# A change to a kernel

A Trainium2 kernel in raw Bass. Each change is traced through the code before it is run; then its result is given, and at the end why.

## The inputs

The reference program's inputs, by name, type and shape:

~~~text
x: float32 [64, 512, 512]
ctx_1024: float32 [64, 77, 512]
L0_xattn_Wq: float32 [512, 16, 32]
L0_xattn_Wk: float32 [512, 4, 32]
L0_xattn_Wv: float32 [512, 4, 32]
L0_xattn_Wo: float32 [32, 512]
L0_ffn_weight: float32 [512, 512]
L0_ffn_bias: float32 [512]
~~~

## The kernel

This version passes the check below. Parts that the changes do not touch are left out, as marked.

~~~python
from contextlib import ExitStack
import numpy as np
import concourse.bass as bass
from concourse import mybir
B, S, E = 64, 512, 512
CTX = 77
HEADS, GROUPS, D = 4, 4, 32
HD = HEADS * D
P = 128
EC = E // P
TPB = S // P
NP_ = B * TPB // 2
NT = B * TPB
SC = HEADS * CTX
VC = D + 2
HALF = P // 2
CHUNKS = 5
STARTS = [min(c * P, 2 * SC - P) for c in range(CHUNKS)]
FIRST_HEAD, HEADS_OF = (0, 1, 3, 4, 5), (3, 3, 2, 3, 3)
CROWS = B * CTX
CT = CROWS // P
CLAST = CROWS - CT * P
XS = 4
UN = 2 * XS
GRP = NP_ // UN
KEPT = 16
KEPT_TURNS = KEPT // XS
SLOTS = KEPT + XS
RING = SLOTS // XS
assert (B - KEPT) % KEPT == 0
ZEROED = 8
BR = 9
KFIRST = 8
CRING = 12
ORING = 8
WC = 2 * HD + HEADS
WQ_SUM, WQ_MEAN, WQ_CENTRE = 9, 14, 16
FW_SUM, FW_MEAN, FW_CUT, FW_TERN = 13, 19, 21, 22
BIAS_ROWS = 17
FW_T = FW_TERN + 4
KV_AHEAD = (14, 20)
X_AHEAD = (28, 32, 35, 38)
PROJ, ROPE, SCORE, VALUE, HEAD, RESID, STAT, RSTD = range(8)
BACK = RSTD - SCORE
FEW = 4
EPS = 1e-5
MAGIC = float(12582912 + 0x6600)
HALF_OFFSET = 1536.0
ROPE_BASE = 10000.0
def segments():
    out = []
    for c, start in enumerate(STARTS):
        for n in range(2 * HEADS):
            lo, hi = max(c * P, CTX * n), min(c * P + P, CTX * (n + 1))
            if lo < hi:
                assert FIRST_HEAD[c] <= n < FIRST_HEAD[c] + HEADS_OF[c]
                out.append((c, lo - start, hi - lo, n - FIRST_HEAD[c], n % HEADS, lo - CTX * n))
    return out
def build(nc, x, ctx_in, wq, wk, wv, wo, fw, fb, ident_d, qcos_d, qsin_d, kcos_d, ksin_d, out):
    F32, F32R = mybir.dt.float32, mybir.dt.float32r
    F16, BF16 = mybir.dt.float16, mybir.dt.bfloat16
    ALU, ACT, AX = mybir.AluOpType, mybir.ActivationFunctionType, mybir.AxisListType
    SEGS = segments()
    K_DMAS, V_DMAS = HEADS, len(SEGS)
# ... lines 65 to 68 left out
    with stack:
        def sb(name, shape, dt=F32):
            return stack.enter_context(nc.sbuf_tensor(name, shape, dt))
        def sem(name):
            return stack.enter_context(nc.semaphore(name))
        k_scr = nc.dram_tensor("k_scr", (P, CROWS), F32, kind="Internal").ap()
        v_scr = nc.dram_tensor("v_scr", (CROWS, HEADS, VC), F32, kind="Internal").ap()
        v_pairs = v_scr.rearrange("(c n a) h d -> c a n h d", n=2, a=CTX)
        with nc.sbuf_tensor("wkv_parts", [P, 2, EC, WC], F32R) as wkv_r, \
                nc.sbuf_tensor("cT_parts", [P, 2, 2, EC, P], F32R) as cT_parts:
            pass
        PARTS = 2 * EC * WC + 2 * 2 * EC * P
        x1_sb = sb("x1_sb", [P, SLOTS * TPB * E])
        x_sb = x1_sb[:, KEPT * TPB * E:].rearrange("p (k t e) -> p k t e", k=XS, t=TPB)
        with nc.sbuf_tensor("qm_sb", [P, 2, 2, E], F32) as qm_sb, \
                nc.sbuf_tensor("q16T_sb", [P, 2 * TPB, EC, P], F16) as q16T_sb, \
                nc.sbuf_tensor("u_sb", [P, 2, TPB, E], F32) as u_sb:
# ... lines 86 to 109 left out
        ve_sb = sb("ve_sb", [P, 2, 2, 2])
        rs_flat = sb("rs_sb", [P, (NP_ + BACK) * 4])
        rs_sb = rs_flat[:, :].rearrange("p (j t n) -> p j t n", t=2, n=2)
        mx_sb = sb("mx_sb", [P, 2, 2, HEADS // 2])
# ... lines 114 to 120 left out
        ident = sb("ident", [P, P])
        ident16 = sb("ident16", [P, P], F16)
        ones_sb = sb("ones_sb", [P, P])
        wT = sb("wT", [P, EC, E], F16)
        bones = sb("bones", [P, P], BF16)
        brow = sb("brow", [P, E], BF16)
# ... lines 127 to 129 left out
        def early(*shape):
            n = int(np.prod(shape))
            v = x1_sb[:, at[0]:at[0] + n]
            at[0] += n
            names = "abcd"[:len(shape)]
            return v.rearrange(f"p ({' '.join(names)}) -> p {' '.join(names)}",
                               **{k: s for k, s in zip(names, shape)})
# ... lines 137 to 165 left out
        xT_ps, y_ps, sc_ps, pT_ps = (
            stack.enter_context(nc.psum_tensor(n, [P, 2, 512], F32)) for n in ("xT_ps", "y_ps", "sc_ps", "pT_ps"))
        bank = [ps[:, n, :] for ps in (xT_ps, y_ps, sc_ps, pT_ps) for n in range(2)]
        def rows_of(ps, at0, n):
            return ps[:, :, at0:at0 + n * HALF].rearrange("p h (c r) -> p c h r", c=n)
        def scores():
            return sc_ps[:, :, 0:SC].rearrange("p n (h a) -> p n h a", a=CTX)
# ... lines 173 to 196 left out
        rs_ready = sem("rs_ready")
        xT_done, xT_copied, q_done, q_copied = (
            sem(n) for n in ("xT_done", "xT_copied", "q_done", "q_copied"))
        rope_mul, qr_ready, qT_done, qT_copied = (
            sem(n) for n in ("rope_mul", "qr_ready", "qT_done", "qT_copied"))
        sc_done, mx_ready, sub_done, exp_done_t = (
            sem(n) for n in ("sc_done", "mx_ready", "sub_done", "exp_done_t"))
        pT_done, pT_copied, pv_done, pv_copied = (
            sem(n) for n in ("pT_done", "pT_copied", "pv_done", "pv_copied"))
        rinv_ready, o_part, o_ready, os_ready, wq_mean, wq_centred = (
            sem(n) for n in ("rinv_ready", "o_part", "o_ready", "os_ready", "wq_mean", "wq_centred"))
        wq_summed = sem("wq_summed")
        oT_done, oT_copied, y_done, added_t, sq_done, amax_done = (
            sem(n) for n in ("oT_done", "oT_copied", "y_done", "added_t", "sq_done", "amax_done"))
        bn_step, mv_ready, mean_ready = sem("bn_step"), sem("mv_ready"), sem("mean_ready")
        most_scaled = sem("most_scaled")
        mid, var_ready, scale_T, scale_row, scale_B, scale_ready, bias_ready = (
            sem(n) for n in ("mid", "var_ready", "scale_T", "scale_row", "scale_B",
                             "scale_ready", "bias_ready"))
        quant_01, quant_23, qT2_done, qT2_copied, ffn_half, ffn_done, mean_added, sum_done_t = (
            sem(n) for n in ("quant_01", "quant_23", "qT2_done", "qT2_copied", "ffn_half", "ffn_done", "mean_added", "sum_done_t"))
        def at_least(eng, s, n):
            if isinstance(n, int) and n <= 0:
                return
            eng.wait_ge(s, n)
        def steps(eng, step):
            for k in range(UN):
                step(k, k, 0)
            with eng.Fori(1, GRP) as g:
                for k in range(UN):
                    step(g * UN + k, k, g)
            step(NP_, 0, GRP)
        def late(j):
            return j, j % UN, j // UN
        def stage(i, k, g, lag):
            if isinstance(i, int) and not 0 <= i - lag < NP_:
                return None
            return i - lag, (k - lag) % UN, g + (k - lag) // UN
        def x1_at(kj, gj, t=None):
            off = (gj % KEPT_TURNS) * (UN * 2 * E) + kj * 2 * E
            if t is None:
                return x1_sb[:, bass.ds(off, 2 * E)]
            return x1_sb[:, bass.ds(off + t * E, E)]
        def x1_turn(g, k):
            return (g % RING) * (XS * TPB * E) + k * TPB * E
        def stat_of(a, j, t, back):
            return a[:, bass.ds((j - KEPT if back else j + B - KEPT) * TPB + t, 1)]
        def rs2_of(j, t, back):
            return rs_flat[:, bass.ds(((j - KEPT if back else j + B - KEPT) * TPB + t) * 2 + 4 * BACK + 1, 1)]
        def wv_cols(part):
            return wkv_r[:, part, :, HD:WC].rearrange("p c (h d) -> p c h d", h=HEADS)
        def wv_part(part):
            return wv_cols(part)[:, :, :, 0:D]
        def wv_mean(part):
            return wv_cols(part)[:, :, :, D]
        block = stack.enter_context(nc.Block())
        @block.sync
        def _(sp):
# ... lines 255 to 268 left out
            def x_load(b):
                for n in range(2):
                    sp.dma_start(x_sb[:, b, 2 * n:2 * n + 2, :], xv[b, :, 2 * n:2 * n + 2, :])\
                      .then_inc(x_in[2 * b + n], 16)
            def k_step(c, n, heads):
                for h in heads:
                    sp.dma_start(k_blk[D * h:D * h + D, n, :, CTX * (h % 2):CTX * (h % 2) + CTX],
                                 k_scr[D * h:D * h + D, bass.ds(c * (2 * CTX), 2 * CTX)]
                                 .rearrange("d (n a) -> d n a", n=2)).then_inc(k_in[n], 16)
            def v_step(c, n, segs):
                for w, r, rows, m, h, a in segs:
                    sp.dma_start(v_blk[r:r + rows, n, w, :, m, :],
                                 v_pairs[bass.ds(c, 1), a:a + rows, :, h, :].rearrange("c a n d -> (c a) n d"))\
                      .then_inc(v_in[n], 16)
            def k_fetch(c, n, heads):
                sp.wait_ge(sc_done, 4 * c - 4)
                k_step(c, n, heads)
            def v_fetch(c, n, segs):
                sp.wait_ge(pv_done, 4 * c - 4)
                v_step(c, n, segs)
# ... lines 289 to 329 left out
            for k in range(XS):
                sp.sem_inc(x1_out[k], 16 * KEPT_TURNS)
            def batch_step(b, k, g, store=True):
                for n in range(2):
                    at_least(sp, added_t, 4 * (b - XS) + 2 * n + 2)
                    sp.dma_start(x_sb[:, k, 2 * n:2 * n + 2, :].rearrange("p t e -> p (t e)"),
                                 xv[bass.ds(b, 1), :, 2 * n:2 * n + 2, :].rearrange("b p t e -> p (b t e)"))\
                      .then_inc(x_in[2 * k + n], 16)
                if store:
                    store_x1(b - XS, k, g - 1)
            def store_x1(b, k, g):
                sp.dma_start(ov[bass.ds(b, 1)].rearrange("b p t e -> p (b t e)"),
                             x1_sb[:, bass.ds((g % KEPT_TURNS) * (XS * TPB * E) + k * TPB * E, TPB * E)])\
                  .then_inc(x1_out[k], 16)
            def kv_fetch(b, k, g):
                c, n = g * (XS // 2) + k // 2, k // 2
                if k % 2 == 0:
                    v_fetch(c, n, SEGS[:6])
                    k_fetch(c, n, (2, 3))
                else:
                    v_step(c, n, SEGS[6:])
                    if not isinstance(b, int) or b + 1 < B:
                        k_fetch(c + 1, 1 - n, (0, 1))
# ... lines 353 to 360 left out
            def result_out(g, k, b):
                sp.wait_ge(sum_done_t, (g * XS + k) * TPB + TPB)
                sp.dma_start(ov[bass.ds(b, 1)].rearrange("b p t e -> p (b t e)"),
                             x1_sb[:, bass.ds(x1_turn(g, k), TPB * E)]).then_inc(y_out[k], 16)
            def x1_back(g, k):
                sp.wait_ge(y_out[k], (g - RING) * 16 + 16)
                sp.dma_start(x1_sb[:, bass.ds(x1_turn(g, k), TPB * E)],
                             ov[bass.ds(g * XS + k - KEPT, 1)].rearrange("b p t e -> p (b t e)"))\
                  .then_inc(x1_in[k], 16)
            for k in range(XS):
                sp.wait_ge(x1_out[k], 16 * KEPT_TURNS + 16 * ((B - KEPT) // XS))
            def two_out(g, k, first):
                for n in range(2):
                    result_out(g, k + n, (g * XS + k + n) - KEPT + (B if first else 0))
            def two_back(j, n):
                for m in range(2):
                    x1_back(j + (n + m) // XS, (n + m) % XS)
# ... lines 378 to 381 left out
            for j in range(0, KEPT, 2):
                two_out(j // XS, j % XS, True)
                n = j - 2 + SLOTS
                if j >= 2:
                    two_back(n // XS, n % XS)
            FULL = (B - SLOTS + 2) // XS
# ... lines 388 to 399 left out
        def _(pool):
# ... lines 401 to 409 left out
            def swapped(ap):
                return ap.rearrange("p (a b) -> p a b", b=2)[:, :, ::-1]
# ... lines 412 to 430 left out
            def turned(j, kj, table, dst):
                half = slice(2 * (kj % 2), 2 * (kj % 2) + 2)
                pool.tensor_tensor(dst[:, :].rearrange("p (t h d) -> p t h d", t=2, h=HEADS),
                                   q_sb[:, :].rearrange("p (t h d) -> p t h d", t=2, h=HEADS),
                                   table[:, half, :].unsqueeze(2).broadcast_to([P, 2, HEADS, D]),
                                   ALU.mult).then_inc(rope_mul, 1)
            def rope_first(j, kj, gj):
                at_least(pool, qr_ready, j)
                pool.wait_ge(q_copied, j + 1)
                turned(j, kj, qcos, qa_sb)
            def rope_sum(j, kj, gj):
                at_least(pool, qT_done, j)
                pool.wait_ge(rope_mul, 2 * j + 2)
                pool.tensor_tensor(qr_sb[:, :].rearrange("p (a b) -> p a b", b=2),
                                   qa_sb[:, :].rearrange("p (a b) -> p a b", b=2),
                                   swapped(qb_sb[:, :]), ALU.add).then_inc(qr_ready, 1)
            def var_eps(js, ks, at, score, rstd):
                if score:
                    pool.wait_ge(mv_ready, 2 * score[0] + 2)
                if rstd:
                    pool.wait_ge(sq_done, 2 * rstd[0] + 2)
                pool.tensor_tensor(ve_sb[:, ks % 2, :, at], mv_sb[:, ks, :, 1:3][:, :, at], eps_sb[:, :, at],
                                   ALU.add).then_inc(var_ready, 1)
            def root(js, ks, at):
                pool.wait_ge(var_ready, js + 1)
                pool.tensor_tensor(rs_sb[:, bass.ds(js, 1), :, at].rearrange("p a t n -> p (a t) n"),
                                   ve_sb[:, ks % 2, :, at], mhalf[:, :, at], ALU.pow).then_inc(rs_ready, 1)
            def head_parts(j, kj, gj):
                pool.wait_ge(rinv_ready, j + 1)
                pool.tensor_tensor(pw_sb[:, :, :, :].rearrange("p t h d -> p (t h) d"),
                                   pv_sb[:, :, :, 0:D + 1].rearrange("p t h d -> p (t h) d"),
                                   rinv_sb[:, :, :].rearrange("p t h -> p (t h)").unsqueeze(2)
                                   .broadcast_to([P, 2 * HEADS, D + 1]), ALU.mult).then_inc(o_part, 1)
            def head_pairs(j, kj, gj):
                pool.wait_ge(o_part, 2 * j + 1)
                pool.tensor_tensor(pw2_sb[:, :, :, :], pw_sb[:, :, 0:2, :], pw_sb[:, :, 2:4, :],
                                   ALU.add).then_inc(o_part, 1)
            def head_sum(j, kj, gj):
                at_least(pool, oT_done, j)
                pool.wait_ge(o_part, 2 * j + 2)
                pool.tensor_tensor(o_sb[:, :, :], pw2_sb[:, :, 0, :], pw2_sb[:, :, 1, :],
                                   ALU.add).then_inc(o_ready, 1)
                pool.tensor_tensor(os_sb[:, :, 0, :], pw2_sb[:, :, 0, 0:D], pw2_sb[:, :, 1, 0:D],
                                   ALU.add).then_inc(o_ready, 1)
            def head_mean(j, kj, gj):
                pool.wait_ge(o_ready, 2 * j + 1)
                pool.tensor_tensor(mean1[:, bass.ds(2 * j, 2)], o_sb[:, :, D], mv_sb[:, kj, :, 0],
                                   ALU.add).then_inc(mean_ready, 1)
            def head_low(j, kj, gj):
                pool.wait_ge(o_ready, 2 * j + 2)
                pool.tensor_tensor(os_sb[:, :, 1, :], o_sb[:, :, 0:D], os_sb[:, :, 0, :].bitcast(F32),
                                   ALU.subtract).then_inc(os_ready, 1)
# ... lines 483 to 504 left out
            steps(pool, step)
            last = NP_ - 1
            at = slice(0, 2)
            var_eps(last, last % UN, at, late(last), late(last - BACK))
# ... lines 509 to 515 left out
            at = slice(1, 2)
            for js in range(NP_, NP_ + BACK):
                if js == NP_ + BACK - FEW:
                    pool.wait_ge(amax_done, NP_ - FEW)
                    pool.wait_ge(rs_ready, js)
                    most = amax[:, 0:NT - 2 * FEW].rearrange("p (a t) -> p a t", t=2)
                    pool.tensor_tensor(most, most, rs_sb[:, BACK:NP_ + BACK - FEW, :, 1],
                                       ALU.mult).then_inc(most_scaled, 1)
                var_eps(js, js % UN, at, None, late(js - BACK))
                root(js, js % UN, at)
        @block.scalar
        def _(act):
# ... lines 528 to 532 left out
            def ctx_step(j, m, rows=P):
                act.wait_ge(cT_done, j + 1)
                at_least(act, kv_done, j - 1)
                act.activation(cT_r[m][:, 0, :, 0:rows],
                               bank[m][:, :].rearrange("p (c r) -> p c r", c=EC)[:, :, 0:rows],
                               ACT.Copy).then_inc(cT_copied, 1)
            def ctx_late(j, rows=P):
                m, n = j % 2, j % ORING
                act.wait_ge(kv_done, j + 1)
                at_least(act, k_mul, 2 * (j - 1))
                act.activation(ks_sb[0:rows, m, :], bank[2 + m][0:rows, 0:HD], ACT.Copy).then_inc(k_copied, 1)
                at_least(act, v_out[n], 16 * (j // ORING))
                act.activation(v_sb[0:rows, n, :, 0:D + 1],
                               bank[2 + m][0:rows, HD:WC].rearrange("p (h d) -> p h d", h=HEADS),
                               ACT.Copy).then_inc(v_copied, 1)
            def keys_out(j, rows=P):
                m, n = j % 2, j % ORING
                act.wait_ge(kT_done, j + 1)
                at_least(act, k_out[n], 16 * (j // ORING))
                act.activation(kT_sb[:, n, 0:rows], bank[4 + m][:, 0:rows], ACT.Copy, scale=D ** -0.5)\
                   .then_inc(kT_copied, 1)
            ctx_step(0, 0)
            for j in range(CT + 3):
# ... lines 556 to 562 left out
                if (j - FW_T) % 3 == 0 and 0 <= o < EC:
                    act.wait_ge(fT_done, o + 1)
                    act.activation(wT[:, :, o * P:(o + 1) * P],
                                   bank[6 + o % 2][:, 0:E // 2].bitcast(F16).rearrange("p (c r) -> p c r", c=EC),
                                   ACT.Copy).then_inc(fT_copied, 1)
            def values_copy(j, kj, gj):
                act.wait_ge(pv_done, j + 1)
                at_least(act, o_part, 2 * j)
                act.activation(pv_sb[:, :, :, :].rearrange("p t h d -> p (t h d)"),
                               bank[6][:, 0:2 * HEADS * VC], ACT.Copy).then_inc(pv_copied, 1)
            def queries_copy(j, kj, gj, resid):
                act.wait_ge(qT_done, j + 1)
                if resid:
                    act.wait_ge(oT_done, resid[0] + 1)
                at_least(act, sc_done, j)
                act.activation(qT_sb[:, :].rearrange("p (c h r) -> p c h r", c=2, h=2), rows_of(sc_ps, SC, 2),
                               ACT.Copy).then_inc(qT_copied, 1)
            def heads_copy(j, kj, gj, src):
                act.wait_ge(oT_done, j + 1)
                at_least(act, y_done, j)
                act.activation(oT_sb[:, :].rearrange("p (c h r) -> p c h r", c=1, h=2), src,
                               ACT.Copy).then_inc(oT_copied, 1)
            def square(j, kj, gj, t):
                act.wait_ge(added_t, 2 * j + t + 1)
                at_least(act, sq_done, 2 * j + t)
                act.activation(sq_sb[:, :], x1_at(kj, gj, t), ACT.Square, scale=E ** -0.5,
                               accum_out=mv_sb[:, (kj + BACK) % UN, t, 2:3]).then_inc(sq_done, 1)
            def weights_copy(j, kj, gj):
                act.wait_ge(pT_done, j + 1)
                at_least(act, pv_done, j)
                act.activation(pT_sb[:, :, :].rearrange("p c (h r) -> p c h r", h=2),
                               rows_of(pT_ps, 0, CHUNKS), ACT.Copy).then_inc(pT_copied, 1)
            def exponential(j, kj, gj):
                act.wait_ge(rs_ready, j + 1)
                act.wait_ge(sub_done, j + 1)
                for t in range(2):
                    act.activation(e_sb[:, t, :], e_sb[:, t, :], ACT.Exp,
                                   scale=rs_sb[:, bass.ds(j, 1), t, 0]).then_inc(exp_done_t, 1)
            def step(i, k, g):
# ... lines 602 to 608 left out
                if proj:
# ... lines 610 to 612 left out
                    act.activation(xT_sb[:, :, :, :].rearrange("p t c (h r) -> p (t c) h r", h=2),
                                   rows_of(xT_ps, 0, 2 * EC), ACT.Copy).then_inc(xT_copied, 1)
                    if isinstance(j, int) and j == 0:
                        keys_out(CT - 1)
# ... lines 617 to 625 left out
                if proj:
                    j, kj, gj = proj
                    act.wait_ge(q_done, j + 1)
                    at_least(act, rope_mul, 2 * j)
                    act.activation(q_sb[:, :], bank[0][:, 0:2 * HD], ACT.Copy).then_inc(q_copied, 1)
            steps(act, step)
            last = NP_ - 1
            turned = rows_of(xT_ps, 0, 1)
            values_copy(*late(last - 2))
            queries_copy(*late(last), None)
# ... lines 636 to 650 left out
            for j in (last - 1, last):
                square(*late(j), 0)
                square(*late(j), 1)
            act.wait_ge(scale_ready, 1)
            act.wait_ge(mean_ready, NP_)
            def quantise(g, k, back, ts=(0, 1)):
                j = g * XS + k
                if back:
                    act.wait_ge(x1_in[k], (g - KEPT_TURNS) * 16 + 16)
                at_least(act, qT2_done, 2 * j - 1)
                for t in ts:
                    act.activation(qm_sb[:, 0, t, :], x1_sb[:, bass.ds(x1_turn(g, k) + t * E, E)], ACT.Copy,
                                   bias=MAGIC, scale=rs2_of(j, t, back)).then_inc(quant_01, 1)
            def quantise_2(g, k, back):
                j = g * XS + k
                at_least(act, qT2_done, 2 * j)
                act.activation(qm_sb[:, 1, 0, :], x1_sb[:, bass.ds(x1_turn(g, k) + 2 * E, E)], ACT.Copy,
                               bias=MAGIC, scale=rs2_of(j, 2, back)).then_inc(quant_23, 1)
            def add_mean(g, k, ts, back):
                j = g * XS + k
                for t in ts:
                    at_least(act, sum_done_t, 4 * (j - 2) + t + 1)
                    act.activation(u_sb[:, k % 2, t, :], x1_sb[:, bass.ds(x1_turn(g, k) + t * E, E)], ACT.Identity,
                                   bias=stat_of(mean1, j, t, back)).then_inc(mean_added, 1)
            def turn(g, k, back):
                j = g * XS + k
                left = B - j if isinstance(j, int) else B
                mean_back = not isinstance(j, int) or j + 1 >= KEPT
                if left > 2:
                    quantise(g + (k + 2) // XS, (k + 2) % XS, back)
                if left > 1:
                    add_mean(g + (k + 1) // XS, (k + 1) % XS, (0, 1), mean_back)
                if left > 2:
                    quantise_2(g + (k + 2) // XS, (k + 2) % XS, back)
                if left > 1:
                    add_mean(g + (k + 1) // XS, (k + 1) % XS, (2, 3), mean_back)
# ... lines 687 to 693 left out
            with act.Fori(KEPT_TURNS, B // XS - 1) as g:
                for k in range(XS):
                    turn(g, k, True)
            for j in range(B - XS, B):
                turn(j // XS, j % XS, True)
        @block.vector
        def _(dve):
            done = [0]
            def then(ins):
                done[0] += 1
                ins.then_inc(prep, 1)
                dve.wait_ge(prep, done[0])
            def low_ctx(j, m, rows=P):
                dve.wait_ge(cT_copied, j + 1)
                dve.tensor_tensor(cT_r[m][:, 1, :, 0:rows],
                                  bank[m][:, :].rearrange("p (c r) -> p c r", c=EC)[:, :, 0:rows],
                                  cT_r[m][:, 0, :, 0:rows].bitcast(F32), ALU.subtract).then_inc(clo_ready, 1)
            dve.wait_ge(wo_in, 16)
# ... lines 712 to 715 left out
            dve.wait_ge(fsum_done, 1)
            then(dve.tensor_copy(wbar[:, :], bank[6][:, 0:D]))
            dve.wait_ge(wkv_in, 32)
            then(dve.tensor_tensor(wvw, wv_raw, wbar[:, :].unsqueeze(1).unsqueeze(1).broadcast_to([P, EC, HEADS, D]),
# ... lines 720 to 737 left out
            for j in range(CT + 3):
# ... lines 739 to 747 left out
                if FW_SUM <= j < FW_SUM + EC:
                    c = j - FW_SUM
                    dve.wait_ge(fw_in, 16 * EC)
                    then(dve.tensor_reduce(fsum4[:, c:c + 1], fw_sb[:, c, :], AX.X, ALU.add,
                                           apply_absolute_value=True))
                    if c == EC - 1:
                        dve.tensor_reduce(cols[:, 0:1], fsum4, AX.X, ALU.add).then_inc(fsum_ready, 1)
                if j == WQ_CENTRE:
                    dve.wait_ge(wq_mean, 1)
                    then(dve.tensor_scalar(wq_m[:, :], bank[6][:, 0:HD], 1.0 / E, None, ALU.mult))
                    dve.tensor_tensor(wqs[:, :, :], wqs[:, :, :], wq_m[:, :].unsqueeze(1).broadcast_to([P, EC, HD]),
                                      ALU.subtract).then_inc(wq_centred, 1)
# ... lines 760 to 778 left out
                if j == FW_CUT:
                    dve.wait_ge(fsum_done, 2)
                    then(dve.tensor_scalar(cols[:, 1:2], bank[6][:, HD:HD + 1], 1.0 / (E * E), None, ALU.mult))
                    dve.tensor_scalar(cols[:, 2:3], cols[:, 1:2], 0.5, None, ALU.mult).then_inc(prep, 1)
                    done[0] += 1
                    then(dve.tensor_scalar(cols[:, 3:4], cols[:, 1:2], -0.5, None, ALU.mult))
                    then(dve.tensor_copy(ident16[:, :], ident[:, :]))
                o, part = (j - FW_TERN) // 3, (j - FW_TERN) % 3
                if 0 <= o < EC:
# ... lines 788 to 793 left out
            def inverse(j, kj, gj):
                dve.wait_ge(pv_copied, j + 1)
                dve.reciprocal(rinv_sb[:, :, :], pv_sb[:, :, :, D + 1]).then_inc(rinv_ready, 1)
            def largest_score(j, kj, gj):
                at_least(dve, pT_done, j)
                dve.wait_ge(sc_done, j + 1)
                dve.tensor_reduce(mx_sb[:, :, :, :].rearrange("p n t h -> p n (t h)"), scores(),
                                  AX.X, ALU.max).then_inc(mx_ready, 1)
            def below_largest(j, kj, gj):
                dve.wait_ge(mx_ready, j + 1)
                dve.tensor_tensor(e_sb[:, :, :].rearrange("p t (n h a) -> p n t h a", n=2, a=CTX),
                                  scores().rearrange("p n (t h) a -> p n t h a", t=2),
                                  mx_sb[:, :, :, :].unsqueeze(4).broadcast_to([P, 2, 2, HEADS // 2, CTX]),
                                  ALU.subtract).then_inc(sub_done, 1)
            def add_rows(j, kj, gj, ps=y_ps):
                if kj % 2 == 0:
                    dve.wait_ge(x1_out[kj // 2], gj * 16 + 16)
                for t in range(2):
                    dve.wait_ge(y_done, j + 1)
                    dve.scalar_tensor_tensor(out=x1_at(kj, gj, t), in0=x_sb[:, kj // 2, 2 * (kj % 2) + t, :],
                                             scalar=mv_sb[:, kj, t, 0:1], in1=ps[:, t, :],
                                             op0=ALU.subtract, op1=ALU.add).then_inc(added_t, 1)
            def largest_row(j, kj, gj):
                dve.wait_ge(added_t, 2 * j + 2)
                dve.tensor_reduce(amax[:, bass.ds(2 * j, 2)],
                                  x1_at(kj, gj).rearrange("p (t e) -> p t e", t=2), AX.X, ALU.max,
                                  apply_absolute_value=True).then_inc(amax_done, 1)
            def step(i, k, g):
                proj, rope, score, value, head, resid, stat, rstd = (stage(i, k, g, lag) for lag in range(RSTD + 1))
# ... lines 823 to 844 left out
            steps(dve, step)
            last = NP_ - 1
            inverse(*late(last - 2))
            largest_score(*late(last))
# ... lines 849 to 861 left out
            def mids(ins):
                done[0] += 1
                ins.then_inc(mid, 1)
                dve.wait_ge(mid, done[0])
            dve.wait_ge(amax_done, NP_)
            dve.wait_ge(rs_ready, NP_ + BACK)
            rs2_all = rs_sb[:, BACK:NP_ + BACK, :, 1]
            mids(dve.tensor_tensor(amax[:, NT - 2 * FEW:].rearrange("p (a t) -> p a t", t=2),
                                   amax[:, NT - 2 * FEW:].rearrange("p (a t) -> p a t", t=2),
                                   rs_sb[:, NP_ + BACK - FEW:NP_ + BACK, :, 1], ALU.mult))
            dve.wait_ge(most_scaled, 1)
            dve.tensor_reduce(cols[:, 2:3], amax[:, :], AX.X, ALU.max).then_inc(scale_T, 1)
            dve.wait_ge(scale_row, 1)
            dve.tensor_reduce(row_sb[0:1, 0:1], bank[0][0:1, 0:P], AX.X, ALU.max).then_inc(scale_B, 1)
            dve.wait_ge(scale_row, 2)
            mids(dve.tensor_scalar(cols[:, 4:5], bank[1][:, 0:1], 1.0 / 127.0, None, ALU.mult))
            dve.tensor_tensor(cols[:, 6:7], cols[:, 1:2], cols[:, 4:5], ALU.mult).then_inc(mid, 1)
            done[0] += 1
            mids(dve.reciprocal(cols[:, 5:6], cols[:, 4:5]))
            dve.tensor_scalar(cols[:, 6:7], cols[:, 6:7], 1e-30, None, ALU.max).then_inc(mid, 1)
            done[0] += 1
            dve.tensor_scalar(rs2_all, rs2_all, cols[:, 5:6], None, ALU.mult).then_inc(scale_ready, 1)
            dve.wait_ge(mid, done[0])
            def bias_rows():
# ... lines 886 to 899 left out
            def unoffset(j, m, par):
                dve.wait_ge(qT2_done, 2 * j + m + 1)
                ps = (xT_ps, y_ps)[m]
                dve.tensor_scalar(q16T_sb[:, 4 * par + 2 * m:4 * par + 2 * m + 2, :, :].rearrange("p t c (n r) -> p (t c) n r", n=2),
                                  ps[:, :, 0:E // 2].bitcast(F16).rearrange("p n (b r) -> p b n r", r=HALF),
                                  -HALF_OFFSET, None, ALU.add).then_inc(qT2_copied, 1)
            def add(g, k, t):
                j = g * XS + k
                dve.wait_ge(mean_added, 4 * j + t + 1)
                if t % 2 == 0:
                    dve.wait_ge(ffn_done, 2 * j + t // 2 + 1)
                dve.scalar_tensor_tensor(out=x1_sb[:, bass.ds(x1_turn(g, k) + t * E, E)], in0=bank[4 + t][:, :],
                                         scalar=cols[:, 6:7], in1=u_sb[:, k % 2, t, :], op0=ALU.mult,
                                         op1=ALU.add).then_inc(sum_done_t, 1)
            def quantise(g, k, back, t=3):
                j = g * XS + k
                if back:
                    dve.wait_ge(x1_in[k], (g - KEPT_TURNS) * 16 + 16)
                at_least(dve, qT2_done, 2 * j)
                dve.tensor_scalar(qm_sb[:, t // 2, 1, :], x1_sb[:, bass.ds(x1_turn(g, k) + t * E, E)],
                                  rs2_of(j, t, back), MAGIC, ALU.mult, ALU.add)\
                   .then_inc(quant_23 if t == 3 else quant_01, 1)
            def turn(g, k, back):
                j = g * XS + k
                left = B - j if isinstance(j, int) else B
                for m in range(2):
                    if left > 1:
                        unoffset(j + 1, m, (k + 1) % 2)
                    if m == 1 and left > 2:
                        quantise(g + (k + 2) // XS, (k + 2) % XS, back)
                    for t in range(2):
                        add(g, k, 2 * m + t)
            dve.wait_ge(scale_ready, 1)
            quantise(0, 0, False, 1)
            quantise(0, 0, False)
            unoffset(0, 0, 0)
            bias_rows()
            unoffset(0, 1, 0)
            quantise(0, 1, False)
            for j in range(KEPT):
                turn(j // XS, j % XS, j + 2 >= KEPT)
            with dve.Fori(KEPT_TURNS, B // XS - 1) as g:
                for k in range(XS):
                    turn(g, k, True)
            for j in range(B - XS, B):
                turn(j // XS, j % XS, True)
        @block.tensor
        def _(pe):
            pe.wait_ge(ident_in, 16)
            def ctx_T(j, rows=P):
                n = j % CRING
                pe.wait_ge(c_in[n], j // CRING * 16 + 16)
                at_least(pe, clo_ready, j - 1)
                for c in range(EC):
                    last = pe.transpose(bank[j % 2][:, c * P:c * P + rows],
                                        ctx_sb[0:rows, n, c * P:(c + 1) * P], ident[0:rows, 0:rows])
                last.then_inc(cT_done, 1)
            def ctx_kv(j, n, rows=P):
                m = n % 2
                at_least(pe, v_copied, j - 1)
                pe.wait_ge(clo_ready, j + 1)
                for n, (a, b) in enumerate(((0, 1), (1, 0), (0, 0))):
                    for c in range(EC):
                        last = pe.matmul(bank[2 + m][0:rows, 0:WC], cT_r[m][:, a, c, 0:rows], wkv_r[:, b, c, :],
                                         start=n == 0 and c == 0, stop=n == 2 and c == EC - 1)
                last.then_inc(kv_done, 1)
            def ctx_kT(j, n, rows=P):
                m = n % 2
                pe.wait_ge(kr_ready, j + 1)
                at_least(pe, kT_copied, j - 1)
                pe.transpose(bank[4 + m][:, 0:rows], kr_sb[0:rows, m, :], ident[0:rows, 0:rows])\
                  .then_inc(kT_done, 1)
            ctx_T(0)
            pe.wait_ge(zeroed, ZEROED)
            pe.wait_ge(wo_ready, 1)
            pe.matmul(bank[6][:, 0:D], ones_sb[0:D, :], wo_t[0:D, 0:D], start=True, stop=True).then_inc(fsum_done, 1)
            ctx_T(1)
            pe.wait_ge(whi_ready, 2)
            pe.wait_ge(wlo_ready, 2)
            pe.wait_ge(wvb_ready, 1)
            for j in range(CT + 3):
                if j <= CT:
                    ctx_kv(j, j % 4, P if j < CT else CLAST)
                if j + 2 <= CT:
                    ctx_T(j + 2, P if j + 2 < CT else CLAST)
                if 0 <= j - 2 < CT - 1:
                    ctx_kT(j - 2, j % 4)
                if j == WQ_MEAN:
                    pe.wait_ge(wq_summed, 1)
                    for c in range(EC):
                        last = pe.matmul(bank[6][:, 0:HD], ones_sb[:, :], wqs[:, c, :], start=c == 0, stop=c == EC - 1)
                    last.then_inc(wq_mean, 1)
                elif j == FW_MEAN:
                    pe.wait_ge(fsum_ready, 1)
                    pe.matmul(bank[6][:, HD:HD + 1], ones_sb[:, :], cols[:, 0:1], start=True, stop=True)\
                      .then_inc(fsum_done, 1)
                o = (j - FW_T) // 3
                if (j - FW_T) % 3 == 0 and 0 <= o < EC:
                    pe.wait_ge(f_tern, o + 1)
                    if o >= 2:
                        pe.wait_ge(fT_copied, o - 1)
                    for c in range(EC):
                        last = pe.transpose(bank[6 + o % 2][:, c * P // 2:(c + 1) * P // 2].bitcast(F16),
                                            w16[:, o, c * P:(c + 1) * P], ident16[:, :])
                    last.then_inc(fT_done, 1)
            pe.wait_ge(wq_centred, 1)
            pe.wait_ge(clo_ready, CT + 1)
            qr_count, o_count, q_count, exp_count = (
                pe.alloc_register(n) for n in ("qr_count", "o_count", "q_count", "exp_count"))
            pe.reg_mov(qr_count, UN - SCORE + 1)
            pe.reg_mov(o_count, UN - RESID + 1)
            pe.reg_mov(q_count, UN)
            pe.reg_mov(exp_count, 2 * (UN - VALUE) + 2)
            def held(done_by, n, count, more):
                if isinstance(n, int):
                    pe.wait_ge(done_by, n)
                else:
                    pe.wait_ge(done_by, count)
                    pe.reg_add(count, count, more)
            def halves(ps, at0, src):
                for n in range(2):
                    lo, hi = n * HALF, (n + 1) * HALF
                    last = pe.transpose(ps[0:src.shape[1], n, at0:at0 + HALF], src[lo:hi, :], ident[lo:hi, lo:hi])
                return last
            def turn_queries(j, kj, gj):
                held(qr_ready, j + 1, qr_count, 1)
                for t in range(2):
                    last = halves(sc_ps, SC + t * HALF, qr_sb[:, t * HD:(t + 1) * HD])
                last.then_inc(qT_done, 1)
            def turn_heads(j, kj, gj, ps, at0):
                held(os_ready, j + 1, o_count, 1)
                halves(ps, at0, os_sb[:, :, :, :].rearrange("p t a d -> p (t a d)").bitcast(F32)).then_inc(oT_done, 1)
            def turn_weights(j, kj, gj):
                at_least(pe, pv_copied, j)
                held(exp_done_t, 2 * j + 2, exp_count, 2)
                both = e_sb[:, :, :].rearrange("p t s -> p (t s)")
                for c, start in enumerate(STARTS):
                    last = halves(pT_ps, c * HALF, both[:, start:start + P])
                last.then_inc(pT_done, 1)
            def score_products(j, kj, gj, resid):
                slot, par = kj // 4, kj // 2 % 2
                if kj % 4 == 0:
                    pe.wait_ge(k_in[slot], (gj + 1) * (K_DMAS * 16))
                if resid:
                    pe.wait_ge(oT_copied, resid[0] + 1)
                pe.wait_ge(qT_copied, j + 1)
                for t in range(2):
                    for n in range(2):
                        lo, hi, w = n * HALF, (n + 1) * HALF, SC // 2
                        last = pe.matmul(sc_ps[:, n, t * w:(t + 1) * w], qT_sb[lo:hi, t * P:(t + 1) * P],
                                         k_blk[lo:hi, slot, par, :], start=True, stop=True)
                last.then_inc(sc_done, 1)
            def output_products(j, kj, gj, ps=y_ps, free=0):
                at_least(pe, added_t, 2 * (j - free))
                pe.wait_ge(oT_copied, j + 1)
                for w in range(2):
                    for t in range(2):
                        rows = slice(t * HALF, (t + 1) * HALF)
                        last = pe.matmul(ps[:, t, :], oT_sb[rows, :], wst[rows, w, :], start=w == 0, stop=w == 1)
                last.then_inc(y_done, 1)
            def value_products(j, kj, gj):
                slot, par = kj // 4, kj // 2 % 2
                if kj % 4 == 0:
                    pe.wait_ge(v_in[slot], (gj + 1) * (V_DMAS * 16))
                pe.wait_ge(pT_copied, j + 1)
                for c in (0, 2, 4, 1, 3):
                    at0, n = FIRST_HEAD[c] * VC, HEADS_OF[c]
                    last = pe.matmul(bank[6][:, at0:at0 + n * VC], pT_sb[:, c, :],
                                     v_blk[:, slot, c, par, 0:n, :].rearrange("p h d -> p (h d)"),
                                     start=c == 0, stop=c == 3)
                last.then_inc(pv_done, 1)
            def step(i, k, g):
                proj, rope, score, value, head, resid, stat, rstd = (stage(i, k, g, lag) for lag in range(RSTD + 1))
                if proj:
                    pe.wait_ge(x_in[proj[1]], proj[2] * 16 + 16)
                if score or resid:
                    at_least(pe, sub_done, min(i - SCORE, NP_) if isinstance(i, int) else i - SCORE)
                if score:
                    turn_queries(*score)
                if resid:
                    turn_heads(*resid, sc_ps, SC + P)
                if proj:
                    j, kj, gj = proj
                    if not isinstance(j, int) or j > 0:
                        held(q_copied, j, q_count, 1)
                    for t in range(2):
                        for c in range(EC):
                            last = halves(xT_ps, (t * EC + c) * HALF,
                                          x_sb[:, kj // 2, 2 * (kj % 2) + t, c * P:(c + 1) * P])
                    last.then_inc(xT_done, 1)
                    if isinstance(j, int) and j == 0:
                        ctx_kT(CT - 1, (CT - 1) % 4)
                        ctx_kT(CT, CT % 4, CLAST)
                if value:
                    turn_weights(*value)
                if score:
                    score_products(*score, resid)
                if resid:
                    output_products(*resid)
                if proj:
                    j, kj, gj = proj
                    pe.wait_ge(xT_copied, j + 1)
                    for t in range(2):
                        for c in range(EC):
                            last = pe.matmul(bank[0][:, t * HD:(t + 1) * HD], xT_sb[:, t, c, :], wqs[:, c, :],
                                             start=c == 0, stop=c == EC - 1)
                    last.then_inc(q_done, 1)
                if value:
                    value_products(*value)
            steps(pe, step)
            last = NP_ - 1
            pe.wait_ge(sub_done, last)
            turn_queries(*late(last))
            turn_weights(*late(last - 1))
            score_products(*late(last), None)
            pe.wait_ge(q_copied, NP_)
            turn_heads(*late(last - 3), xT_ps, 0)
            value_products(*late(last - 1))
            output_products(*late(last - 3))
            turn_weights(*late(last))
            turn_heads(*late(last - 2), xT_ps, 0)
            value_products(*late(last))
            pe.wait_ge(sub_done, NP_)
            output_products(*late(last - 2), sc_ps, 1)
            turn_heads(*late(last - 1), xT_ps, 0)
            output_products(*late(last - 1), y_ps, 1)
            turn_heads(*late(last), xT_ps, 0)
            output_products(*late(last), sc_ps, 1)
            pe.wait_ge(scale_T, 1)
            pe.matmul(bank[0][0:1, 0:P], cols[:, 2:3], ident[:, :], start=True, stop=True).then_inc(scale_row, 1)
            pe.wait_ge(scale_B, 1)
            pe.matmul(bank[1][:, 0:1], ones_sb[0:1, :], row_sb[0:1, 0:1], start=True, stop=True)\
              .then_inc(scale_row, 1)
            q01_count, q23_count = pe.alloc_register("q01_count"), pe.alloc_register("q23_count")
            pe.reg_mov(q01_count, 6)
            pe.reg_mov(q23_count, 6)
            def q_T(j, m):
                at_least(pe, qT2_copied, 2 * j + m - 1)
                held(quant_23 if m else quant_01, 2 * j + 2, q23_count if m else q01_count, 2)
                for t in range(2):
                    for c in range(EC):
                        for n in range(2):
                            lo, hi, at0 = n * HALF, (n + 1) * HALF, (t * EC + c) * HALF // 2
                            q16 = qm_sb[lo:hi, m, t, c * P:(c + 1) * P].bitcast(F16)
                            last = pe.transpose(bank[2 * m + n][:, at0:at0 + HALF // 2].bitcast(F16), q16[:, ::2],
                                                ident16[lo:hi, lo:hi])
                last.then_inc(qT2_done, 1)
            def ffn(j, par, m, second):
                if second:
                    pe.wait_ge(ffn_half, 4 * j + 2 * m + 2)
                else:
                    at_least(pe, sum_done_t, 4 * j + 2 * m - 2)
                    pe.wait_ge(qT2_copied, 2 * j + m + 1)
                for c in range(EC):
                    for n in range(2):
                        rows, t = slice(n * HALF, (n + 1) * HALF), 2 * m + (n ^ second)
                        last = pe.matmul(bank[4 + t][:, :], q16T_sb[rows, 4 * par + t, c, :], wT[rows, c, :],
                                         start=second == 0 and c == 0, stop=False)
                        if c == EC - 1 and not second:
                            last.then_inc(ffn_half, 1)
                if second:
                    if isinstance(j, int) and j == 0:
                        pe.wait_ge(bias_ready, 1)
                    for n in range(2):
                        rows, t = slice(n * HALF, (n + 1) * HALF), 2 * m + (n ^ second)
                        last = pe.matmul(bank[4 + t][:, :], bones[rows, :], brow[rows, :], start=False, stop=True)
                    last.then_inc(ffn_done, 1)
            q_T(0, 0)
            q_T(0, 1)
            def batch(j, par, more=True):
                for m in range(2):
                    ffn(j, par, m, 0)
                    if more:
                        q_T(j + 1, m)
                    ffn(j, par, m, 1)
            batch(0, 0)
            with pe.Fori(0, (B - 2) // 2) as h:
                for n in range(2):
                    batch(h * 2 + (n + 1), (n + 1) % 2)
            batch(B - 1, 1, False)
def kernel(**inputs):
    import concourse.bacc as bacc
    from concourse.bass_utils import run_bass_kernel_spmd
    nc = bacc.Bacc("TRN2", target_bir_lowering=False, num_devices=1)
    f = np.float32
    inv = (f(1.0) / f(ROPE_BASE) ** (np.arange(0, D, 2, dtype=f) / f(D))).astype(f)
    def tables(pos):
        ang = pos.astype(f)[..., None] * inv
        c, s = np.cos(ang), np.sin(ang)
        return (np.ascontiguousarray(np.repeat(c, 2, axis=-1), f),
                np.ascontiguousarray(np.stack([s, -s], axis=-1).reshape(*pos.shape, D), f))
    qcos, qsin = tables(np.arange(S).reshape(P, TPB))
    kcos, ksin = tables(np.arange((CT + 1) * P).reshape(CT + 1, P).T % CTX)
    arrays = {
        "in_x": np.asarray(inputs["x"]),
        "in_ctx": np.asarray(inputs["ctx_1024"]),
        "in_wq": np.asarray(inputs["L0_xattn_Wq"]).reshape(E, HEADS, GROUPS, D),
        "in_wk": np.asarray(inputs["L0_xattn_Wk"]).reshape(E, HD),
        "in_wv": np.asarray(inputs["L0_xattn_Wv"]).reshape(E, HD),
        "in_wo": np.asarray(inputs["L0_xattn_Wo"]),
        "in_fw": np.asarray(inputs["L0_ffn_weight"]),
        "in_fb": np.asarray(inputs["L0_ffn_bias"]),
        "c_ident": np.eye(P, dtype=f),
        "c_qcos": qcos,
        "c_qsin": qsin,
        "c_kcos": kcos,
        "c_ksin": ksin,
    }
    aps = [nc.dram_tensor(n, a.shape, mybir.dt.from_np(a.dtype), kind="ExternalInput").ap()
           for n, a in arrays.items()]
    out = nc.dram_tensor("out_y", (B, S, E), mybir.dt.float32, kind="ExternalOutput").ap()
    build(nc, *aps, out)
    got = run_bass_kernel_spmd(nc, [arrays], core_ids=[0])
    return got.results[0]["out_y"]
~~~

## The check

Each version is built for the chip and then run in the instruction-level simulator with its race detector on. The run must end, and the outputs must be finite and agree with the reference within bounds. A version can fail by a data race, a semaphore race, a deadlock, NaN or inf, wrong values, a read of memory that it has not written, or a refusal by the build. The simulator fills memory that was never written with NaN and refuses most reads of bytes that still belong to an earlier tile.

## Change 1, to the kernel above

~~~diff
--- before.py
+++ after.py
@@ -1107,29 +1107,47 @@
                 if value:
                     value_products(*value)
             steps(pe, step)
+            def keep_warm(n, free=7):
+                for _ in range(n):
+                    pe.matmul(bank[free][:, E // 2:E], ident16[:, :], wT[:, 0, 0:E // 2], start=True, stop=True)
             last = NP_ - 1
             pe.wait_ge(sub_done, last)
             turn_queries(*late(last))
+            pe.wait_ge(q_copied, NP_)
+            keep_warm(5, 1)
             turn_weights(*late(last - 1))
             score_products(*late(last), None)
             pe.wait_ge(q_copied, NP_)
             turn_heads(*late(last - 3), xT_ps, 0)
             value_products(*late(last - 1))
             output_products(*late(last - 3))
+            keep_warm(6, 1)
             turn_weights(*late(last))
             turn_heads(*late(last - 2), xT_ps, 0)
+            pe.wait_ge(sub_done, NP_)
+            keep_warm(6, 5)
             value_products(*late(last))
             pe.wait_ge(sub_done, NP_)
             output_products(*late(last - 2), sc_ps, 1)
             turn_heads(*late(last - 1), xT_ps, 0)
+            keep_warm(2)
             output_products(*late(last - 1), y_ps, 1)
+            keep_warm(5)
             turn_heads(*late(last), xT_ps, 0)
+            keep_warm(2)
             output_products(*late(last), sc_ps, 1)
+            for n in (last - 3, last - 2, last - 1, last):
+                pe.wait_ge(amax_done, n)
+                keep_warm(7)
             pe.wait_ge(scale_T, 1)
             pe.matmul(bank[0][0:1, 0:P], cols[:, 2:3], ident[:, :], start=True, stop=True).then_inc(scale_row, 1)
+            keep_warm(4)
             pe.wait_ge(scale_B, 1)
             pe.matmul(bank[1][:, 0:1], ones_sb[0:1, :], row_sb[0:1, 0:1], start=True, stop=True)\
               .then_inc(scale_row, 1)
+            keep_warm(6)
+            pe.wait_ge(scale_ready, 1)
+            keep_warm(5)
             q01_count, q23_count = pe.alloc_register("q01_count"), pe.alloc_register("q23_count")
             pe.reg_mov(q01_count, 6)
             pe.reg_mov(q23_count, 6)
~~~

### Trace

1. The diff, hunk by hunk; all of it sits in the tensor block.
- `keep_warm(n, free=7)`: n matmuls into `bank[free][:, 256:512]`, stationary `ident16`, moving `wT[:, 0, 0:256]`, start and stop both true, no increment.
- After `turn_queries(last)`: a wait `q_copied >= NP_`, then 5 matmuls in bank 1 (`xT_ps[:, 1]`).
- After `output_products(last - 3)`: 6 in bank 1.
- After `turn_heads(last - 2)`: a wait `sub_done >= NP_`, then 6 in bank 5 (`sc_ps[:, 1]`).
- 2, 5 and 2 in bank 7 (`pT_ps[:, 1]`) around the heads of last-1 and last.
- Four waits on `amax_done` for last-3 to last, 7 matmuls after each, bank 7.
- 4 after the first `scale_row`, 6 after the second, a wait `scale_ready >= 1`, and 5 more, bank 7.

2. Operand legality. The output is [128, 256] fp32 at byte 1024 of a 2 KiB bank, so it ends at byte 2048, inside one bank. `ident16` is [128, 128] F16 and `wT[:, 0, 0:256]` is [128, 256] F16, both in SBUF with K = 128. Output is fp32 in PSUM, the only place TensorE writes. These are legal shapes.

3. Who writes the operands? `ident16` is copied by the vector engine at `j == FW_CUT` inside `then`. PE already reads it in the F16 transposes after `f_tern`. `wT[:, :, o*P:(o+1)*P]` is written by ScalarE with `fT_copied`. Columns 0:256 need o = 0 and 1, that is `fT_copied >= 2`. PE waits `fT_copied, o - 1` at o = 2 (value 1) and at o = 3 (value 2). The read is covered directly, and its source is fully written, so no NaN enters. Each has its own `sb` allocation, outside the reused `x1_sb` area.

4. `wait_ge(q_copied, NP_)` moved earlier: can it hang? `turn_queries(last)` has just waited `qr_ready >= NP_`. `rope_sum` gives that after `rope_mul >= 2*last + 2`, and `rope_first(last)` waits `q_copied >= last + 1 = NP_`. The new wait is already met when reached.

5. Bank 1, first burst. The previous use is the last projection's transposes, columns 0:512 of both xT banks. ScalarE reads them under `xT_copied`, and PE waited `xT_copied, j + 1` with j = last before its q products. The q products and `q_sb` copy use bank 0. Step NP_ has no projection, and its resid is NP_-5 = last-4, turned into `sc_ps`. So no reader of bank 1 is open. The next writer is `turn_heads(last - 3, xT_ps, 0)`, on the same engine; the Trainium skill page on TensorE states that matmuls start and complete in program order.

6. Different row tiles in one bank? `halves` writes bank 1 from rows 64:128, and the burst uses all 128 rows. The PSUM page warns about writes from different row tiles in one bank and quadrant. Could a burst and a half-height transpose run together? The burst occupies every row group, including the one needed by the n = 1 transpose. The page's concurrent case is distinct tiles on disjoint row groups; here the row groups overlap, so this is not that case.

7. Bank 1, second burst. `turn_heads(last - 3, xT_ps, 0)` wrote columns 0:64 of banks 0 and 1, and ScalarE copies them with `turned`. Is that copy finished? `output_products(last - 3)` waits `oT_copied >= last - 2`, which follows that copy. The burst comes after it in PE order. The next heads, last-2, are turned only after the burst, and `oT_done` rises only with that later transpose, so ScalarE cannot start reading bank 1 under the burst.

8. Bank 5 burst. Contents: scores of last in columns 0:308, queries in 308:436, older heads in 436:500. The burst overwrites columns 256:512, thus some live-looking scores. Readers of the scores are `largest_score(last)` and `below_largest(last)`, in that order on the vector engine; the second increments `sub_done` to NP_, and the burst waits for NP_. Queries: `score_products(last)` waited `qT_copied >= NP_`. Heads of last-4: their `oT_copied` was waited in step NP_. Nothing later reads old data, since `output_products(last - 2, sc_ps, 1)` writes all 512 columns with `start=w == 0`, clearing the bits first.

9. Can the moved `sub_done >= NP_` deadlock? `turn_weights(last)`, two calls earlier, waits `exp_done_t >= 2*last + 2`, and `exponential(last)` waits `sub_done, last + 1`. So the value is present already. It holds nothing back.

10. Bank 7 bursts near the heads. The previous user is `turn_weights(last)`: 5 chunks of 64, columns 0:320 of banks 6 and 7, overlapping the burst in columns 256:320. The reader is `weights_copy(last)`, raising `pT_copied` to NP_. `value_products(last)` waits `pT_copied, j + 1` = NP_ before its matmuls, and precedes the first bank 7 burst. `values_copy` may still be reading, but only `bank[6]`, another bank. `add_rows` reads `y_ps` or `sc_ps`, banks 2 to 5. No collision with bank 7 appears.

11. The `amax_done` waits: values NP_-4, NP_-3, NP_-2, NP_-1. `largest_row` adds one per pair from the vector engine alone, in queue order, ending at NP_. It needs `added_t`, which needs the output products, all issued by PE before this loop. The pool's wait `amax_done >= NP_ - FEW` clears nothing. All four can be met, each by one ordered source.

12. Around the scale. While bank 7 is written, the vector engine reads `bank[0][0:1, 0:P]` and `bank[1][:, 0:1]`; the default `free=7` keeps the bursts off both. The new wait `scale_ready >= 1` needs `scale_row` 2 (already issued), `rs_ready` and `most_scaled` from the pool, whose squares come from ScalarE. None needs a later PE instruction. `scale_ready` is incremented once and never cleared.

13. After the last burst, PE runs `q_T(0, 0)` in banks 0 and 1, and `ffn(0, 0, 1, 0)` eventually writes bank 7 with `start` true at c = 0. That clears the whole bank's bits, so the identity product does not add into the result. `add` reads bank 7 only after `ffn_done`. `bias_rows` is left out and runs after `scale_ready`; the last 5 matmuls can overlap it. The printed lines give no bank 7 producer for it, and the verdict does not rest on its body.

14. Registers: `held` counts are changed only by calls with non-integer n; the bursts call none. `q01_count` and `q23_count` keep 6. No increment was added, so every later threshold keeps its meaning.

15. Weighing. No step leads to a fault. The riskiest access is the bank 5 burst over the last pair's scores, closed by `pe.wait_ge(sub_done, NP_)`; next is the first bank 7 burst, closed by `pe.wait_ge(pT_copied, j + 1)` in `value_products(last)`. The forecast is that the version passes, the remaining doubt lying in left-out lines.

Verdict before the run: it passes the check (chance of passing: 93 in 100).

### Result

The version passed the check.

## Why change 1 passed

A near version failed with a data race:

~~~text
PsumBankConflict: PSUM bank conflict (core 0): Activation READ(xT_ps) and the earlier PE WRITE(xT_ps) both use PSUM bank 1, partitions 0-31, and nothing orders them: the earlier instruction is PE instruction #7465 and engine Activation is only synchronized with PE instructions through #7459.
Prior Instruction I-7400 :  PE Matmult out=[dt.float32@xT_ps_set+768:[[1024, 128], [1, 256]]] in=[dt.float16@wT_set:[[2048, 128], [1, 256]], dt.float16@ident16_set:[[128, 128], [1, 128]]] start_tensor_calc=True stop_tensor_calc=True tile_size=(128, 128) tile_position=(0, 0) 
[cut]
~~~

From that version to this one:

~~~diff
--- before.py
+++ after.py
@@ -1108,12 +1108,12 @@
                     value_products(*value)
             steps(pe, step)
-            def keep_warm(n):
+            def keep_warm(n, free=7):
                 for _ in range(n):
-                    pe.matmul(xT_ps[:, 1, E // 2:E], ident16[:, :], wT[:, 0, 0:E // 2], start=True, stop=True)
+                    pe.matmul(bank[free][:, E // 2:E], ident16[:, :], wT[:, 0, 0:E // 2], start=True, stop=True)
             last = NP_ - 1
             pe.wait_ge(sub_done, last)
             turn_queries(*late(last))
             pe.wait_ge(q_copied, NP_)
-            keep_warm(5)
+            keep_warm(5, 1)
             turn_weights(*late(last - 1))
             score_products(*late(last), None)
@@ -1122,8 +1122,9 @@
             value_products(*late(last - 1))
             output_products(*late(last - 3))
-            keep_warm(6)
+            keep_warm(6, 1)
             turn_weights(*late(last))
             turn_heads(*late(last - 2), xT_ps, 0)
-            keep_warm(6)
+            pe.wait_ge(sub_done, NP_)
+            keep_warm(6, 5)
             value_products(*late(last))
             pe.wait_ge(sub_done, NP_)
~~~

The easiest place to break is the burst after `turn_heads(*late(last - 2), xT_ps, 0)`. That call's increment of `oT_done` frees ScalarE to copy the heads from both banks of `xT_ps`, and no PE wait follows the copy before the burst.

The near version wrote `xT_ps[:, 1, E // 2:E]`, bank 1. Its message pairs an Activation read of `xT_ps` with PE #7465, with ordering only through #7459. The gap of six likely marks the six matmuls after that turn. Disjoint columns did not help. The skill's PSUM page gives the rule: two engines must not access one bank × quadrant at once, whatever the columns.

Here that burst is `keep_warm(6, 5)`. Bank 5 holds scores in columns 0:308, overlapped by 256:512, and their last reader, `below_largest(last)`, is finished before the burst: `turn_weights(last)` already waited for `exp_done_t`, which follows `sub_done` at `NP_`, and the added `pe.wait_ge(sub_done, NP_)` states that order directly. The bursts left in bank 1 stand where no copy is open: the first after the last `xT_copied` wait, the second after `output_products(last - 3)` waited `oT_copied`. The default `free=7` takes the later bursts to a bank whose reader, `weights_copy(last)`, was awaited through `pT_copied` in `value_products(last)`. It also keeps them off banks 0 and 1, which the vector engine reads for the scale.

On a chip. No chip run of this version is shown, and a pass in the simulator leaves that open.

The trace in hindsight. The forecast was right. Steps 7, 8 and 10 decided it: bank 1 is used only while no head copy is open, bank 5 after `sub_done` reaches `NP_`, and bank 7 after `pT_copied` reaches `NP_`.

Step 4 is false in "moved earlier": the diff adds a second `pe.wait_ge(q_copied, NP_)` and the old one stays. Step 9 is false in "the moved `sub_done >= NP_`": that wait is added too, and the old one remains after `value_products(*late(last))`. Neither alters the conclusion.

Step 13 touched the left-out body of `bias_rows`; the pass shows no simulator conflict there. It also bears out steps 11 and 12, that the `amax_done` and `scale_ready` waits do not hang, in the simulator only.

To carry over. When filler matmuls are added between a PE transpose and the other engine's copy of its result, check the whole PSUM bank and its open readers, not the columns, and find the PE wait that covers the last reader.
